# A change to a kernel

A Trainium2 kernel in Tile for eight cores. Each change is traced through the code before it is run; then its result is given, and at the end why.

## The inputs

From the reference program:

~~~python
kernel_name = 'mk_perceiver_d1_seqx_r2_eb7e4a'
~~~

The reference program's inputs, by name, type and shape, before any split over the cores:

~~~text
x: bfloat16 [8, 64, 512]
ctx_1024: bfloat16 [8, 1601, 512]
L0_xattn_Wq: bfloat16 [512, 512]
L0_xattn_bq: bfloat16 [512]
L0_xattn_Wkv: bfloat16 [512, 1024]
L0_xattn_bkv: bfloat16 [1024]
L0_xattn_Wproj: bfloat16 [512, 512]
L0_xattn_bproj: bfloat16 [512]
L0_attn_WQ: bfloat16 [16, 512, 64]
L0_attn_WK: bfloat16 [16, 512, 64]
L0_attn_WV_down: bfloat16 [16, 512, 64]
L0_attn_WV_up: bfloat16 [16, 64, 512]
L0_ffn_Wg: bfloat16 [512, 8]
L0_ffn_bg: bfloat16 [8]
L0_ffn_W1: bfloat16 [8, 512, 2048]
L0_ffn_b1: bfloat16 [8, 2048]
L0_ffn_W2: bfloat16 [8, 2048, 512]
L0_ffn_b2: bfloat16 [8, 512]
~~~

## The kernel

This version passes the check below.

~~~python
from concourse import mybir
import concourse.bass as bass
BF = mybir.dt.bfloat16
F32 = mybir.dt.float32
I32 = mybir.dt.int32
ALU = mybir.AluOpType
ACT = mybir.ActivationFunctionType
AX = mybir.AxisListType
GROUPS = [list(range(8))]
RANKS = ("core_a", "core_b", "hbm")
FMIN = -3.4028234663852886e38
LN_EXP_SET = 6
CAP = 256
DEN_LO, DEN_HI = 1e-30, 1e35
def input_shard_spec():
    return {
        "x": (RANKS, None, None),
        "ctx_1024": (RANKS, None, None),
        "L0_ffn_W1": (RANKS, None, None),
        "L0_ffn_W2": (RANKS, None, None),
        "L0_ffn_b1": (RANKS, None),
        "L0_ffn_b2": (RANKS, None),
    }
def kernel(tc, ins, outs):
    nc = tc.nc
    V, S, G, T, SP = nc.vector, nc.scalar, nc.gpsimd, nc.tensor, nc.sync
    KG = [(1536, 1, 65), (0, 4, 128), (512, 4, 128), (1024, 4, 128)]
    with (
        tc.tile_pool(name="one", bufs=1) as one,
        tc.tile_pool(name="work", bufs=2) as work,
        tc.tile_pool(name="ps_a", bufs=3, space=bass.MemoryType.PSUM) as psa,
        tc.tile_pool(name="ps_b", bufs=2, space=bass.MemoryType.PSUM) as psb,
        tc.tile_pool(name="ps_c", bufs=2, space=bass.MemoryType.PSUM) as psc,
        tc.tile_pool(name="ps_d", bufs=1, space=bass.MemoryType.PSUM) as psd,
    ):
        def sb(name, shape, dt=BF, tag=None):
            return one.tile(shape, dt, name=name, tag=tag or name)
        def wk_(name, shape, dt=BF):
            return work.tile(shape, dt, name=name, bufs=2 if name == "cT" else 1)
        def pa(shape, dt=F32):
            return psa.tile(shape, dt, name="pa")
        def pb(shape, dt=F32):
            return psb.tile(shape, dt, name="pb")
        def pc(shape, dt=F32):
            return psc.tile(shape, dt, name="pc")
        def after(a, b):
            tc.add_manual_dep(a.ins, b.ins.name, mybir.DependencyInfo(mybir.DependencyClass.NoSync, mybir.DependencyReason.DATA), reason="order")
        def row(ap):
            return ap.rearrange("(o c) -> o c", o=1)
        S.add_instruction(mybir.InstLoadActFuncSet(name=nc.get_next_instruction_name(), act_func_set_id=LN_EXP_SET, engine=mybir.EngineType.Activation, ins=[], outs=[]))
        av = psd.tile([128, 512], F32, name="av")
        line = [None]
        def kept(inst):
            if line[0] is not None:
                if line[0] is not True:
                    after(inst, line[0])
                line[0] = inst
        def mm(*args, **kw):
            kept(T.matmul(*args, **kw))
        def flp(*args):
            kept(T.transpose(*args))
        def keep_busy(n, to, rhs):
            for _ in range(n):
                mm(to[:, 0:rhs.shape[1]], wz[:], rhs, start=True, stop=True, skip_group_check=True)
        ctx = ins["ctx_1024"][0]
        Wkv = ins["L0_xattn_Wkv"].rearrange("(k p) c -> p k c", p=128)
        ctx_sb = [sb(f"ctx{g}", [kw, nt, 512]) for g, (_, nt, kw) in enumerate(KG)]
        def load_ctx(g):
            r0, nt, kw = KG[g]
            SP.dma_start(out=ctx_sb[g][:], in_=ctx[r0:r0 + nt * kw, :].rearrange("(p t) d -> p t d", t=nt))
        wk = sb("wk", [128, 4, 512])
        wv = sb("wv", [128, 4, 512])
        wq = sb("wq", [128, 4, 512])
        bqT = sb("bqT", [128, 4])
        x_sb = sb("x_sb", [64, 512])
        bpj = sb("bpj", [64, 512])
        load_ctx(0)
        for h in range(2):
            SP.dma_start(out=ctx_sb[1][:, 2 * h:2 * h + 2, :], in_=ctx[0:512, :].rearrange("(p t) d -> p t d", t=4)[:, 2 * h:2 * h + 2, :])
        SP.dma_start(out=x_sb[:], in_=ins["x"][0])
        for h in range(2):
            SP.dma_start(out=wk[:, :, 256 * h:256 * h + 256], in_=Wkv[:, :, 256 * h:256 * h + 256])
        SP.dma_start(out=wq[:], in_=ins["L0_xattn_Wq"].rearrange("(k p) c -> p k c", p=128))
        SP.dma_start(out=bqT[:], in_=ins["L0_xattn_bq"].rearrange("(m p) -> p m", p=128))
        SP.dma_start(out=wv[:], in_=Wkv[:, :, 512:1024])
        load_ctx(2)
        load_ctx(3)
        wp = sb("wp", [128, 4, 512])
        SP.dma_start(out=wp[:], in_=ins["L0_xattn_Wproj"].rearrange("(k p) c -> p k c", p=128))
        SP.dma_start(out=bpj[:], in_=row(ins["L0_xattn_bproj"]).to_broadcast([64, 512]))
        bvT = sb("bvT", [128, 4])
        SP.dma_start(out=bvT[:], in_=ins["L0_xattn_bkv"][512:1024].rearrange("(k p) -> p k", p=128))
        def headw(name, key):
            t = one.tile([128, 4, 16, 64], BF, name=name, tag=name)
            for k in range(4):
                SP.dma_start(out=t[:, k], in_=ins[key].rearrange("n (k p) d -> k p n d", k=4)[k])
            return t
        wU = sb("wU", [128, 8, 512])
        SP.dma_start(out=wU[:], in_=ins["L0_attn_WV_up"].rearrange("(q h) d e -> (h d) q e", h=2))
        wK = headw("wK", "L0_attn_WK")
        wQ = headw("wQ", "L0_attn_WQ")
        wD = headw("wD", "L0_attn_WV_down")
        wg = sb("wg", [128, 4, 8])
        SP.dma_start(out=wg[:], in_=ins["L0_ffn_Wg"].rearrange("(k p) e -> p k e", k=4))
        bg = sb("bg", [64, 8])
        SP.dma_start(out=bg[:], in_=row(ins["L0_ffn_bg"]).to_broadcast([64, 8]))
        w1 = sb("w1", [128, 4, 2048])
        SP.dma_start(out=w1[:], in_=ins["L0_ffn_W1"][0].rearrange("(k p) h -> p k h", k=4))
        b1 = sb("b1", [128, 16])
        SP.dma_start(out=b1[:], in_=ins["L0_ffn_b1"][0].rearrange("(p k) -> p k", k=16))
        b2 = sb("b2", [128, 512])
        SP.dma_start(out=b2[:], in_=ins["L0_ffn_b2"][0:1, :].to_broadcast([128, 512]))
        w2 = sb("w2", [128, 16, 512])
        SP.dma_start(out=w2[:], in_=ins["L0_ffn_W2"][0].rearrange("(p k) c -> p k c", k=16))
        wz = sb("wz", [128, 128])
        V.memset(wz[:], 0.0)
        ident = sb("ident", [128, 128])
        G.memset(ident[:], 0.0)
        G.affine_select(out=ident[:], in_=ident[:], compare_op=ALU.not_equal, fill=1.0, base=0, pattern=[[-1, 128]], channel_multiplier=1)
        qT = sb("qT", [128, 4, 64])
        eps = sb("eps", [128, 1], F32)
        G.memset(eps[:], 1e-5)
        va = []
        for g, (_, nt, kw) in enumerate(KG):
            t = sb(f"va{g}", [kw, nt, 16, 33])
            G.memset(t[:, :, :, 32:33], 1.0)
            va.append(t)
        def ln_stats(src, n, tag, behind_of):
            st = sb(tag + "_st", [n, 6], F32)
            after(V.bn_stats(out=st[:], in_=src), behind_of)
            mv = sb(tag + "_mv", [n, 2], F32)
            V.bn_aggr(out=mv[:], in_=st[:])
            return mv
        def rsqrt(out, src, bias=0.0):
            n = src.shape[0]
            S.activation(out, src, ACT.Ln, bias=eps[0:n])
            S.activation(out, out, ACT.Exp, scale=-0.5, bias=bias)
        xn1T = sb("xn1T", [128, 4, 64])
        def q_in():
            xps = pb([128, 4, 64], BF)
            for k in range(4):
                flp(xps[:, k, :], xn1[:, k * 128:(k + 1) * 128], ident[0:64, 0:64])
            V.tensor_copy(xn1T[:], xps[:])
        def q_proj():
            qps = pb([128, 4, 64])
            for m in range(4):
                for k in range(4):
                    mm(qps[:, m, :], wq[:, k, m * 128:(m + 1) * 128], xn1T[:, k, :], start=(m == 0 and k == 0), stop=(k == 3), skip_group_check=True)
            V.tensor_tensor(out=qT[:], in0=qps[:], in1=bqT[:].unsqueeze(2).to_broadcast([128, 4, 64]), op=ALU.add)
        scale = 32 ** -0.5
        kT = [sb(f"kT{g}", [128, 4, nt * kw]) for g, (_, nt, kw) in enumerate(KG)]
        marks = {}
        behind = []
        def scores(u, negmax=None):
            kw = KG[u[0][0]][2]
            n = len(u)
            pt = work.tile([128, 2, 1024], BF, name="pt", bufs=2)
            bank = [(pb, pc)[i // 2]([128, 2, 256]) for i in range(4)]
            for j, (g, t) in enumerate(u):
                for m in range(4):
                    for i in range(4):
                        hs = slice(32 * i, 32 * i + 32)
                        mm(bank[i][0:kw, j, m * 64:(m + 1) * 64], kT[g][hs, m, t * kw:(t + 1) * kw], qT[hs, m, :],
                                 start=(j == 0 and m == 0), stop=True, skip_group_check=True)
            for i in range(4):
                if negmax is not None:
                    sel, mT = negmax
                    for j in range(n):
                        for m in range(4):
                            mm(bank[i][0:kw, j, m * 64:(m + 1) * 64], sel[:, 2 * m + i // 2, 0:kw], mT[:, (i % 2) * 64:(i % 2) * 64 + 64], start=False, stop=True, skip_group_check=True)
                marks["act"] = S.activation(pt[0:kw, 0:n, i * 256:(i + 1) * 256], bank[i][0:kw, 0:n, :], ACT.Exp, scale=scale)
            return pt
        def attend(u, j, pt, first, last):
            g, t = u[j]
            kw = KG[g][2]
            for a in range(2):
                for i in range(4):
                    p = 4 * a + i
                    for h in range(2):
                        m = 2 * a + h
                        mm(av[64 * h:64 * h + 64, p * 33:p * 33 + 33], pt[0:kw, j, i * 256 + m * 64:i * 256 + m * 64 + 64], va[g][0:kw, t, 4 * m + i, :],
                           start=(first and p == 0), stop=last, skip_group_check=True)
        UNITS = [[(0, 0)]] + [[(g, t), (g, t + 1)] for g in (1, 2, 3) for t in (0, 2)]
        cTs = {}
        def flip(g, t, pool=pa, cp=V.tensor_copy):
            kw = KG[g][2]
            if g not in cTs:
                cTs[g] = wk_("cT", [128, 4, 4, 128])
            ps = pool([128, 4, 128], BF)
            for k in range(4):
                flp(ps[:, k, 0:kw], ctx_sb[g][:, t, k * 128:(k + 1) * 128], ident[0:kw, 0:kw])
            return cp(cTs[g][:, :, t, 0:kw], ps[:, :, 0:kw])
        def keys(g, between={}, pools=(pa, pa, pa, pa)):
            _, nt, kw = KG[g]
            n = nt * kw
            for m in range(4):
                between.get(m, lambda: None)()
                ps = pools[m]([128, 512])
                for k in range(4):
                    rhs = cTs[g][:, k, :, :].rearrange("p t c -> p (t c)")[:, 0:n]
                    mm(ps[:, 0:n], wk[:, k, m * 128:(m + 1) * 128], rhs, start=(k == 0), stop=(k == 3))
                (V.tensor_copy if m % 2 == 0 else S.copy)(kT[g][:, m, :], ps[:, 0:n])
        def values(g, t):
            kw = KG[g][2]
            ps = pa([128, 512])
            if (g, t) == UNITS[-1][-1]:
                for h, cp in enumerate((V.tensor_copy, S.copy)):
                    if h:
                        ps = pa([128, 256])
                    for k in range(4):
                        mm(ps[0:kw, 0:256], cTs[g][:, k, t, 0:kw], wv[:, k, 256 * h:256 * h + 256], start=(k == 0), stop=(k == 3))
                    cp(va[g][:, t, 8 * h:8 * h + 8, 0:32], ps[0:kw, 0:256].rearrange("p (h d) -> p h d", d=32))
                return
            for k in range(4):
                mm(ps[0:kw, :], cTs[g][:, k, t, 0:kw], wv[:, k, :], start=(k == 0), stop=(k == 3))
            marks["dve"] = V.tensor_copy(va[g][:, t, :, 0:32], ps[0:kw].rearrange("p (h d) -> p h d", d=32))
        line[0] = True
        keep_busy(22, av, wz[:])
        flip(0, 0)
        for t in range(4):
            flipped = flip(1, t, (pb, pc)[t // 2], (S.copy, V.tensor_copy)[t % 2])
        mv1 = ln_stats(x_sb[:], 64, "ln1", flipped)
        r1 = sb("r1", [64, 1], F32)
        rsqrt(r1[:], mv1[:, 1:2])
        xn1 = sb("xn1", [64, 512])
        V.tensor_scalar(out=xn1[:], in0=x_sb[:], scalar1=mv1[:, 0:1], scalar2=r1[:], op0=ALU.subtract, op1=ALU.mult)
        keys(1, {1: lambda: keys(0, {}, (pc, pc, pb, pb)), 2: q_in, 3: q_proj})
        def unit(n, last):
            u = UNITS[n]
            pt = scores(u)
            if n > 1:
                for j in range(len(UNITS[n - 1])):
                    attend(UNITS[n - 1], j, last, False, False)
            ahead = u[0][0] in (1, 2)
            final = ahead and u[-1][1] == 3
            for j, (g, t) in enumerate(u):
                if ahead and not (final and j):
                    flip(g + 1, t)
                    if final:
                        flip(g + 1, 3)
                values(g, t)
                if n == 1 and j == 0:
                    attend(UNITS[0], 0, last, True, False)
                if final and j == 0:
                    keys(g + 1)
            behind.append(dict(marks, pe=line[0]))
            return pt
        pt = None
        for n in range(len(UNITS) - 1):
            pt = unit(n, pt)
        ln8 = sb("ln8", [128, 1], F32)
        G.memset(ln8[:], -2.0794415416798357)
        identf = sb("identf", [128, 128], F32)
        G.tensor_copy(identf[:], ident[:])
        mean1 = sb("mean1", [128, 128])
        G.memset(mean1[:], 1.0 / 512)
        blk = sb("blk", [128, 128])
        G.memset(blk[:], 0.0)
        G.memset(blk[0:64, 0:64], 1.0)
        G.memset(blk[64:128, 64:128], 1.0)
        eye = sb("eye", [128, 64])
        maskT = sb("maskT", [128, 8, 64])
        G.memset(eye[:], 0.0)
        G.memset(maskT[:], 0.0)
        for h in range(2):
            hs = slice(64 * h, 64 * h + 64)
            G.affine_select(out=eye[hs], in_=eye[hs], compare_op=ALU.not_equal, fill=1.0, base=0, pattern=[[1, 64]], channel_multiplier=-1)
            G.affine_select(out=maskT[hs], in_=maskT[hs], compare_op=ALU.is_ge, fill=-1e30, base=0, pattern=[[0, 8], [-1, 64]], channel_multiplier=1)
        qk = sb("qk", [128, 8, 128])
        G.memset(qk[:], 0.0)
        iota8 = sb("iota8", [128, 8], F32)
        G.iota(iota8[:], pattern=[[1, 8]], base=0, channel_multiplier=0, allow_small_or_imprecise_dtypes=True)
        iotaC = sb("iotaC", [128, CAP])
        G.iota(iotaC[:], pattern=[[1, CAP]], base=1, channel_multiplier=0, allow_small_or_imprecise_dtypes=True)
        upto = sb("upto", [128, 128])
        G.memset(upto[:], 1.0)
        G.affine_select(out=upto[:], in_=upto[:], compare_op=ALU.is_ge, fill=0.0, base=0, pattern=[[1, 128]], channel_multiplier=-1)
        onesb = sb("onesb", [128, 128])
        G.memset(onesb[:], 1.0)
        pid = nc.gpsimd.partition_id()
        own = sb("own", [128, 4, 128])
        G.memset(own[:], 0.0)
        ido = ident[0:64, 0:64].rearrange("p (t q) -> p t q", t=4)
        G.tensor_copy(own[0:64, :, bass.ds(pid * 16, 16)], ido)
        pidf = sb("pidf", [128, 1], F32)
        G.tensor_copy(pidf[:], iota8[:, bass.ds(pid, 1)])
        def centre(w, n, tag, units, by=1.0):
            rm = sb(tag + "_rm", [128, n], F32)
            rmb = sb(tag + "_rmb", [128, n])
            for k in range(n):
                jk = wk_("cjunk", [128, 512])
                after(S.activation(jk[:], w[:, k, :], ACT.Identity, accum_out=rm[:, k:k + 1]), behind[units[k]]["act"])
            after(V.tensor_scalar(out=rm[:], in0=rm[:], scalar1=1.0 / 512, scalar2=None, op0=ALU.mult), behind[units[-1]]["dve"])
            V.tensor_scalar(out=rmb[:], in0=rm[:], scalar1=by, scalar2=None, op0=ALU.mult)
            for k in range(n):
                if by == 1.0:
                    V.tensor_scalar(out=w[:, k, :], in0=w[:, k, :], scalar1=rm[:, k:k + 1], scalar2=None, op0=ALU.subtract)
                else:
                    after(V.tensor_scalar(out=w[:, k, :], in0=w[:, k, :], scalar1=rm[:, k:k + 1], scalar2=by, op0=ALU.subtract, op1=ALU.mult), behind[4 + k // 4]["dve"])
            return w, rmb
        wpc, wpm = centre(wp, 4, "wp", [0, 0, 1, 1])
        wUc, wUm = centre(wU, 8, "wU", [1, 2, 2, 2, 3, 3, 4, 4], 1.0 / 16)
        xb = sb("xb", [64, 512], F32)
        G.tensor_tensor(out=xb[:], in0=x_sb[:], in1=bpj[:], op=ALU.add)
        mvb = ln_stats(xb[:], 64, "xb", behind[3]["dve"])
        V.tensor_scalar(out=xb[:], in0=xb[:], scalar1=mvb[:, 0:1], scalar2=None, op0=ALU.subtract)
        bw = pa([128, 8])
        for m in range(4):
            for k in range(4):
                mm(bw[:, m:m + 1], wpc[:, k, m * 128:(m + 1) * 128], bvT[:, k:k + 1], start=(m == 0 and k == 0), stop=True, skip_group_check=True)
        bws = sb("bws", [128, 4], F32)
        V.tensor_copy(bws[:], bw[:, 0:4])
        xrp = pa([128, 4, 64])
        for m in range(4):
            flp(xrp[:, m, :], xb[:, m * 128:(m + 1) * 128], identf[0:64, 0:64])
        xrT = sb("xrT", [128, 4, 64], F32)
        V.tensor_tensor(out=xrT[:], in0=xrp[:], in1=bws[:].unsqueeze(2).to_broadcast([128, 4, 64]), op=ALU.add)
        pt = unit(len(UNITS) - 1, pt)
        for j in range(2):
            attend(UNITS[-1], j, pt, False, j == 1)
        B4 = [128, 4, 64]
        B8 = [128, 8, 64]
        rec = sb("rec", [128, 8], F32)
        aoT = sb("aoT", [128, 2, 128])
        x1T = sb("x1T", B4, F32)
        x2T = sb("x2T", B4, F32)
        x2c = sb("x2c", [64, 512], F32)
        pay = sb("pay", [64, 280], F32)
        vd = sb("vd", B8)
        x1b = sb("x1b", B4)
        x2b = sb("x2b", B4)
        def bc(ap, n):
            return ap.unsqueeze(1).to_broadcast([ap.shape[0], n, ap.shape[1]])
        def cross_out(busy=None):
            ao = wk_("ao", [128, 8, 32])
            avv = av[:, 0:264].rearrange("p (g c) -> p g c", c=33)
            V.reciprocal(rec[:], avv[:, :, 32])
            for b in range(2):
                ps = slice(4 * b, 4 * b + 4)
                V.tensor_tensor(out=ao[:, ps], in0=avv[:, ps, 0:32], in1=rec[:, ps].unsqueeze(2).to_broadcast([128, 4, 32]), op=ALU.mult)
            if busy:
                busy(BUSY[0], wz[:])
            for b in range(2):
                aops = pa([128, 128], BF)
                flp(aops[:], ao[:, 4 * b:4 * b + 4, :].rearrange("p q d -> p (q d)"), ident[:])
                (V.tensor_copy, S.copy)[b](aoT[:, b, :], aops[:])
            if busy:
                busy(BUSY[1], wz[:])
            prj = pb(B4)
            for i in range(4):
                for m in range(4):
                    mm(prj[:, m, :], wpc[:, i, m * 128:(m + 1) * 128], aoT[:, i // 2, 64 * (i % 2):64 * (i % 2) + 64],
                       start=(i == 0 and m == 0), stop=(i == 3), skip_group_check=True)
            V.tensor_tensor(out=x1b[:], in0=prj[:], in1=xrT[:], op=ALU.add)
            V.tensor_tensor(out=x1T[:], in0=prj[:], in1=xrT[:], op=ALU.add)
        def mean_square(sq, out, cols):
            for k in range(4):
                mm(out, sq[:, k, :], cols, start=(k == 0), stop=(k == 3)) if cols.shape[1] == 1 else \
                    mm(out, cols, sq[:, k, :], start=(k == 0), stop=(k == 3))
        def headproj(w, ps, p0, p1, first=True):
            for pr in range(p0, p1):
                for k in range(4):
                    mm(ps[:, pr - p0, :], w[:, k, 2 * pr:2 * pr + 2, :].rearrange("p n d -> p (n d)"), x1b[:, k, :],
                       start=(first and pr == p0 and k == 0), stop=(k == 3), skip_group_check=True)
        def resid(r2):
            rp = wk_("rp", [128, 64], F32)
            G.tensor_scalar(out=rp[:], in0=r2[:], scalar1=1.0, scalar2=None, op0=ALU.add)
            dn = wk_("dn", B4, F32)
            G.tensor_tensor(out=dn[:], in0=x1T[:], in1=bc(rp[:], 4), op=ALU.mult)
            return dn
        def finish(dn, busy=None):
            dl = pa(B4)
            for pr in range(8):
                for m in range(4):
                    mm(dl[:, m, :], wUc[:, pr, m * 128:(m + 1) * 128], vd[:, pr, :], start=(pr == 0 and m == 0), stop=(pr == 7), skip_group_check=True)
            V.tensor_tensor(out=x2b[:], in0=dl[:], in1=dn[:], op=ALU.add)
            V.tensor_tensor(out=x2T[:], in0=dl[:], in1=dn[:], op=ALU.add)
            sq = wk_("csq", B4)
            S.activation(sq[:], x2b[:], ACT.Square)
            if busy:
                busy(BUSY[3], wz[:])
            xb = [pc([64, w, 128], BF) for w in (1, 3)]
            for m in range(4):
                flp(xb[m > 0][:, max(m - 1, 0), :], x2b[:, m, :], ident[:])
            lps = pa([64, 8])
            for k in range(4):
                mm(lps[:], x2b[:, k, :], wg[:, k, :], start=(k == 0), stop=(k == 3))
            vr = pa([64, 4])
            mean_square(sq, vr[:, 0:1], mean1[:, 0:1])
            fps = pa([64, 8])
            mm(fps[:], onesb[:, 0:64], okb[:], start=True, stop=True)
            r3 = wk_("r3", [64, 1], F32)
            rsqrt(r3[:], vr[:, 0:1])
            V.tensor_copy(pay[:, 272:280], fps[:])
            payb = pay[:, 0:256].bitcast(BF)
            lg = wk_("lg", [64, 8], F32)
            V.scalar_tensor_tensor(out=lg[:], in0=lps[:], scalar=r3[:], in1=bg[:], op0=ALU.mult, op1=ALU.add)
            S.activation(payb[:, 128:512], xb[1][:].rearrange("p a b -> p (a b)"), ACT.Copy, scale=r3[:])
            V.max(out=pay[:, 256:264], in_=lg[:])
            V.tensor_scalar(out=payb[:, 0:128], in0=xb[0][:].rearrange("p a b -> p (a b)"), scalar1=r3[:], scalar2=None, op0=ALU.mult)
            done = V.max_index(out=pay[:, 264:272].bitcast(mybir.dt.uint32), in_max=pay[:, 256:264], in_values=lg[:])
            xp = pb([64, 4, 128])
            for m in range(4):
                flp(xp[:, m, :], x2T[:, m, :], identf[:])
            after(V.tensor_copy(x2c[:], xp[:].rearrange("p a b -> p (a b)")), done)
        BUSY = (7, 4, 9, 10, 8, 10, 2)
        spare = pc([128, 512])
        def busy(n, rhs):
            keep_busy(n, spare, rhs)
        cross_out(busy)
        kS = sb("kS", B8)
        kq = sb("kq", B8)
        dT = sb("dT", B8)
        ex = sb("ex", B8)
        exf = ex[:].rearrange("p a b -> p (a b)")
        rq = sb("rq", [128, 1], F32)
        r2 = wk_("br", [128, 64], F32)
        H = [slice(0, 4), slice(4, 8)]
        sq2 = wk_("bsq", B4)
        S.activation(sq2[:], x1b[:], ACT.Square)
        busy(BUSY[2], wz[:])
        qps = [pa([128, 4, 64]) for _ in range(2)]
        headproj(wQ, qps[0], 0, 4)
        vps = pa([128, 64])
        mean_square(sq2, vps[:], mean1[:])
        rsqrt(r2[:], vps[:])
        rqj = sb("rqj", [128, 64], F32)
        V.scalar_tensor_tensor(out=rqj[:], in0=r2[:], scalar=0.125, in1=eye[:], op0=ALU.mult, op1=ALU.mult, accum_out=rq[:])
        headproj(wQ, qps[1], 4, 8)
        for i, cp in ((0, V.tensor_copy), (1, S.copy)):
            for h in range(2):
                hs = slice(64 * h, 64 * h + 64)
                cp(qk[hs, H[i], 64 * h:64 * h + 64], qps[i][hs])
        kps = [pb([128, 4, 64]) for _ in range(2)]
        for i in range(2):
            headproj(wK, kps[i], 4 * i, 4 * i + 4)
            V.tensor_tensor(out=kS[:, H[i], :], in0=kps[i][:], in1=bc(r2[:], 4), op=ALU.mult)
        sT = [pc([128, 4, 64]) for _ in range(2)]
        for i in range(2):
            mm(sT[i][:].rearrange("p a b -> p (a b)"), ident[:], maskT[:, H[i], :].rearrange("p a b -> p (a b)"), start=True, stop=True, skip_group_check=True)
        dps = av[:].rearrange("p (a b) -> p a b", b=64)
        headproj(wD, dps, 0, 4)
        for i in range(2):
            for pr in range(4 * i, 4 * i + 4):
                mm(sT[i][:, pr % 4, :], qk[:, pr, :], kS[:, pr, :], start=False, stop=True, skip_group_check=True)
            S.activation(ex[:, H[i], :], sT[i][:], ACT.Exp, scale=rq[:])
        for i in range(2):
            V.tensor_tensor(out=kq[:, H[i], :], in0=qps[i][:], in1=kS[:, H[i], :], op=ALU.mult)
        headproj(wD, dps[:, 4:8, :], 4, 8)
        V.tensor_tensor(out=dT[:], in0=dps, in1=bc(r2[:], 8), op=ALU.mult)
        dn = resid(r2)
        dg = pa([128, 4, 2])
        for i in range(4):
            mm(dg[:, i, :], kq[:, 2 * i:2 * i + 2, :].rearrange("p a b -> p (a b)"), blk[:, 63:65], start=(i == 0), stop=True, skip_group_check=True)
        dge = sb("dge", [128, 8], F32)
        S.activation(dge[:], dg[:].rearrange("p a b -> p (a b)"), ACT.Exp, scale=rq[:])
        d2 = pa([128, 4, 2])
        for i in range(4):
            mm(d2[:, i, :], exf[:, i * 128:(i + 1) * 128], blk[:, 63:65], start=(i == 0), stop=True, skip_group_check=True)
        rr = sb("rr", [128, 8], F32)
        V.reciprocal(rr[:], d2[:].rearrange("p a b -> p (a b)"))
        rrb = sb("rrb", [128, 8])
        V.tensor_tensor(out=rrb[:], in0=rr[:], in1=dge[:], op=ALU.mult)
        nps = pb(B8)
        spare = pb([128, 512])
        busy(BUSY[4], wz[:])
        for i in range(4):
            for h in range(2):
                mm(nps[64 * h:64 * h + 64, 2 * i:2 * i + 2, :].rearrange("p a b -> p (a b)"), rrb[:, 2 * i + h:2 * i + h + 1].to_broadcast([128, 64]), ident[:],
                   start=(i == 0), stop=True, skip_group_check=True)
        for h in (slice(0, 2), slice(2, 5), slice(5, 8)):
            vdi = V.tensor_tensor(out=vd[:, h, :], in0=nps[:, h, :], in1=dT[:, h, :], op=ALU.mult)
        junk = sb("junk", [128, 4, 64])
        zc = sb("zc", [128, 2], F32)
        for i in range(2):
            after(V.tensor_scalar(out=junk[:], in0=sT[i][:], scalar1=0.0, scalar2=0.0, op0=ALU.is_equal, op1=ALU.add, accum_out=zc[:, i:i + 1]), vdi)
        G.tensor_tensor(out=zc[:, 0:1], in0=zc[:, 0:1], in1=zc[:, 1:2], op=ALU.add)
        bad = sb("bad", [128, 3, 8], F32)
        for i, r in enumerate((rr, rec)):
            G.tensor_scalar(out=bad[:, i], in0=r[:], scalar1=1.0 / DEN_HI, scalar2=None, op0=ALU.is_ge)
            G.tensor_scalar(out=bad[:, 2], in0=r[:], scalar1=1.0 / DEN_LO, scalar2=None, op0=ALU.is_le)
            G.tensor_tensor(out=bad[:, i], in0=bad[:, i], in1=bad[:, 2], op=ALU.mult)
        G.tensor_tensor(out=bad[:, 1], in0=bad[:, 0], in1=bad[:, 1], op=ALU.mult)
        G.tensor_scalar(out=bad[:, 2, 0:1], in0=zc[:, 0:1], scalar1=0.0, scalar2=None, op0=ALU.is_equal)
        okb = sb("okb", [128, 8])
        G.tensor_scalar(out=okb[:], in0=bad[:, 1], scalar1=bad[:, 2, 0:1], scalar2=None, op0=ALU.mult)
        finish(dn, busy)
        ev = sb("ev", [128, 4, 280], F32)
        evb = ev[:, :, 0:256].bitcast(BF)
        m8 = ev[:, :, 256:264]
        i8 = ev[:, :, 264:266].bitcast(mybir.dt.uint32)
        chosen = sb("chosen", [128, 4, 2])
        s1 = chosen[:, :, 0]
        sel = sb("sel", [128, 4])
        p1 = sb("p1", [128, 4], F32)
        gate = sb("gate", [128, 4], F32)
        P = sb("P", [128, 4, CAP])
        Pg = sb("Pg", [128, 4, CAP])
        xg = sb("xg", [128, 4, CAP])
        hT = [sb(f"hT{i}", [128, 8, CAP], tag=f"ctx{i + 1}") for i in range(2)]
        x2n = sb("x2n", [128, 512])
        G.memset(x2n[64:128], 0.0)
        dl9 = sb("dl9", [128, 4, 8], F32)
        gj = sb("gj", [1, 1], F32)
        zz4 = sb("zz4", [128, 4], F32)
        gd = sb("gd", [128, 4], F32)
        def exchange():
            with tc.collective(replica_groups=GROUPS, shared_outs=[ev[:]], sems=1) as cc:
                inc = cc.remote_dma_broadcast_einops(ev[:], pay[:], remote_sem=cc.sems[0], repeat="R (t p) f -> S (R p) t f", sizes={"t": 4, "p": 16})
                cc.wait_inc(cc.sems[0], inc, acquire=[ev[:]])
        def route():
            V.tensor_scalar(out=chosen[:], in0=i8, scalar1=pidf[:], scalar2=None, op0=ALU.is_equal)
            marks["sel"] = V.tensor_tensor(out=sel[:], in0=chosen[:, :, 0], in1=chosen[:, :, 1], op=ALU.add)
            pos = pa([128, 4])
            for j in range(2):
                mm(pos[:], upto[:], chosen[:, :, j], start=(j == 0), stop=False, skip_group_check=True)
            for t in range(1, 4):
                for j in range(2):
                    mm(pos[:, t:4], onesb[:], chosen[:, 0:4 - t, j], start=False, stop=(t == 3 and j == 1), skip_group_check=True)
            marks["p1"] = V.tensor_tensor(out=p1[:], in0=pos[:], in1=sel[:], op=ALU.mult)
        def gates():
            after(V.tensor_tensor(out=dl9[:], in0=m8, in1=m8[:, :, 0:1].to_broadcast([128, 4, 8]), op=ALU.subtract), marks["sel"])
            S.activation(dl9[:], dl9[:], ACT.Exp)
            S.activation(gj[:], dl9[0:1, 0, 0:1], ACT.Gelu)
        def gates_end():
            after(V.tensor_reduce(out=zz4[:], in_=dl9[:], axis=AX.X, op=ALU.add), marks["p"])
            e2 = dl9[:, :, 1]
            V.tensor_scalar(out=gd[:], in0=e2, scalar1=1.0, scalar2=None, op0=ALU.add)
            V.scalar_tensor_tensor(out=gd[:], in0=zz4[:], scalar=1e-12, in1=gd[:], op0=ALU.mult, op1=ALU.max)
            V.reciprocal(gd[:], gd[:])
            after(V.tensor_tensor(out=gate[:], in0=sel[:], in1=s1, op=ALU.subtract), marks["p"])
            V.tensor_tensor(out=gate[:], in0=gate[:], in1=e2, op=ALU.mult)
            V.tensor_tensor(out=gate[:], in0=gate[:], in1=s1, op=ALU.add)
            V.tensor_tensor(out=gate[:], in0=gate[:], in1=gd[:], op=ALU.mult)
        def gather(p):
            for t in range(4):
                marks["p"] = V.tensor_scalar(out=P[:, t, :], in0=iotaC[:], scalar1=p[:, t:t + 1], scalar2=None, op0=ALU.is_equal)
            if line[0] is not None:
                busy(BUSY[6], w1[:, 0, 0:512])
            xps = [pb([128, 2, CAP]), pc([128, 1, CAP]), pc([128, 1, CAP])]
            for j, k0 in enumerate((0, 2)):
                for t in range(4):
                    for k in (k0, k0 + 1):
                        mm(xps[max(k - 1, 0)][:, k % 2 if k < 2 else 0, :], evb[:, t, k * 128:(k + 1) * 128], P[:, t, :],
                           start=(t == 0 and k != 1), stop=(t == 3), skip_group_check=True)
            S.copy(xg[:, 0:2, :], xps[0][:])
            V.tensor_copy(xg[:, 2:3, :], xps[1][:])
            S.copy(xg[:, 3:4, :], xps[2][:])
        def transposed(p, PT):
            for t in range(4):
                V.tensor_scalar(out=Pg[:, t, :], in0=iotaC[:], scalar1=p[:, t:t + 1], scalar2=gate[:, t:t + 1], op0=ALU.is_equal, op1=ALU.mult)
            for c in range(2):
                ps = pa([128, 4, 128], BF)
                for t in range(4):
                    T.transpose(ps[:, t, :], Pg[:, t, c * 128:(c + 1) * 128], ident[:])
                V.tensor_copy(PT[:, c, :, :], ps[:])
        def ffn1():
            for m in range(16):
                ps = (pb, pc)[m % 2]([128, CAP])
                for k in range(4):
                    T.matmul(ps[:], w1[:, k, m::16], xg[:, k, :], start=(k == 0), stop=(k == 3))
                S.activation(hT[m // 8][:, m % 8, :], ps[:], ACT.Gelu, bias=b1[:, m:m + 1])
        DH = [(0, 256), (256, 256)]
        def ffn2(y, dh, behind_of=None):
            c0, n = DH[dh]
            for c in range(2):
                ps = pc([128, n])
                for m in range(16):
                    T.matmul(ps[:], hT[m // 8][:, m % 8, c * 128:(c + 1) * 128], w2[:, m, c0:c0 + n], start=(m == 0), stop=(m == 15))
                out = V.tensor_tensor(out=y[:, c, :], in0=ps[:], in1=b2[:, c0:c0 + n], op=ALU.add)
                if c and behind_of is not None:
                    after(out, behind_of)
        def residual():
            mups = pa([64, 4])
            for i in range(4):
                mm(mups[:, 0:1], aoT[:, i // 2, 64 * (i % 2):64 * (i % 2) + 64], wpm[:, i:i + 1], start=(i == 0), stop=False)
            for k in range(4):
                mm(mups[:, 0:1], bvT[:, k:k + 1].to_broadcast([128, 64]), wpm[:, k:k + 1], start=False, stop=False)
            for pr in range(8):
                mm(mups[:, 0:1], vd[:, pr, :], wUm[:, pr:pr + 1], start=False, stop=(pr == 7))
            mu = wk_("mu", [64, 1], F32)
            V.tensor_tensor(out=mu[:], in0=mups[:, 0:1], in1=mvb[:, 0:1], op=ALU.add)
            V.tensor_scalar(out=x2n[0:64], in0=x2c[:], scalar1=mu[:], scalar2=None, op0=ALU.add)
        def moe(name, PTs, ys):
            n_pass = len(PTs)
            for i in range(n_pass):
                p = p1
                if i:
                    p = wk_("p2", [128, 4], F32)
                    V.tensor_scalar(out=p[:], in0=p1[:], scalar1=float(-CAP * i), scalar2=None, op0=ALU.add)
                gather(p)
                line[0] = None
                if not i:
                    gates_end()
                ffn1()
                transposed(p, PTs[i])
                if n_pass > 1:
                    for dh in range(2):
                        ffn2(ys[i][dh], dh)
            for dh, (c0, n) in enumerate(DH):
                if n_pass == 1:
                    ffn2(ys[0][dh], dh, marks["zr"] if dh else None)
                yy = one.tile([128, 4, n], BF, name=f"yy{dh}{name}", tag=f"yy{dh}")
                z = one.tile([64, n], BF, name=f"z{dh}{name}", tag=f"z{dh}")
                ps = [(pb, pa)[t % 2]([128, n]) for t in range(4)]
                if dh:
                    for t in range(4):
                        T.matmul(ps[t][:], own[:, t, :], x2n[:, c0:c0 + n], start=True, stop=False)
                for t in range(4):
                    for i in range(n_pass):
                        for c in range(2):
                            T.matmul(ps[t][:], PTs[i][:, c, t, :], ys[i][dh][:, c, :], start=(not dh and i == 0 and c == 0), stop=(i == n_pass - 1 and c == 1))
                for t in range(4):
                    marks["yy"] = (V.tensor_copy, S.copy)[t % 2](yy[:, t, :], ps[t][:])
                    if t == 2:
                        marks["yyv"] = marks["yy"]
                with tc.collective(replica_groups=GROUPS, shared_outs=[z[:]], shared_ins=[yy[:]], sems=1) as cc:
                    inc = cc.remote_dma_broadcast_einops(z[:], yy[:], remote_sem=cc.sems[0], reduce="R (S p) t n -> S (t p) n", op=ALU.add)
                    cc.wait_inc(cc.sems[0], inc, acquire=[z[:]], acquire_for_writing=[yy[:]])
                if not dh:
                    zr = one.tile([64, n], BF, name=f"zr{name}", tag="zr")
                    marks["zr"] = V.tensor_tensor(out=zr[:], in0=z[:], in1=x2n[0:64, 0:n], op=ALU.add)
                    z = zr
                fin = one.tile([64, 8, n], BF, name=f"fin{dh}{name}", tag=f"fin{dh}")
                with tc.collective(replica_groups=GROUPS, shared_outs=[fin[:]], sems=1, stream=1) as cc:
                    inc = cc.remote_dma_broadcast_einops(fin[:], z[:], remote_sem=cc.sems[0], repeat="R p f -> S p R f")
                    cc.wait_inc(cc.sems[0], inc, acquire=[fin[:]])
                SP.dma_start(out=outs[0][:, :, c0:c0 + n].rearrange("b p f -> p b f"), in_=fin[:])
        PT1 = sb("PT1", [128, 2, 4, 128])
        y1 = [sb(f"y1{dh}", [128, 2, n]) for dh, (_, n) in enumerate(DH)]
        exchange()
        residual()
        busy(BUSY[5], w1[:, 0, 0:512])
        route()
        gates()
        moe("a", [PT1], [y1])
        chk = sb("chk", [128, 64])
        i8f = sb("i8f", [128, 4, 2], F32)
        after(V.tensor_copy(i8f[:], i8), marks["p"])
        eq = [sb(f"eq{i}", [128, 4, 8]) for i in range(2)]
        for i in range(2):
            V.tensor_tensor(out=eq[i][:], in0=iota8[:].unsqueeze(1).to_broadcast([128, 4, 8]), in1=i8f[:, :, i:i + 1].to_broadcast([128, 4, 8]), op=ALU.is_equal)
        V.tensor_tensor(out=chk[:, 0:32].rearrange("p (t e) -> p t e", t=4), in0=eq[0][:], in1=eq[1][:], op=ALU.add)
        after(V.tensor_scalar(out=chk[:, 32:64].rearrange("p (t e) -> p t e", t=4), in0=ev[:, :, 272:280], scalar1=127.5, scalar2=10.0, op0=ALU.is_lt, op1=ALU.mult), marks["p"])
        cps = pa([1, 64])
        T.matmul(cps[:], onesb[:, 0:1], chk[:], start=True, stop=True)
        cn = sb("cn", [1, 9], F32)
        after(V.tensor_reduce(out=cn[:, 0:8], in_=cps[:, 0:32].rearrange("p (t e) -> p e t", t=4), axis=AX.X, op=ALU.add), marks["yyv"])
        after(V.tensor_reduce(out=cn[:, 8:9], in_=cps[:, 32:64], axis=AX.X, op=ALU.add), marks["yyv"])
        V.tensor_scalar(out=cn[:, 8:9], in0=cn[:, 8:9], scalar1=float(CAP), scalar2=None, op0=ALU.mult)
        cm = sb("cm", [1, 1], F32)
        V.tensor_reduce(out=cm[:], in_=cn[:], axis=AX.X, op=ALU.max)
        flag = sb("flag", [1, 1], I32)
        V.tensor_scalar(out=flag[:], in0=cm[:], scalar1=CAP + 0.5, scalar2=None, op0=ALU.is_gt)
        fv = nc.values_load(flag[0:1, 0:1], min_val=0, max_val=1)
        with tc.If(fv != 0):
            qb = wk_("qb", [128, 4, 256])
            V.memset(qb[:], 0.0)
            for j in range(4):
                V.tensor_copy(qb[32 * j:32 * j + 32, :, 64 * j:64 * j + 64], qT[32 * j:32 * j + 32])
            mx = wk_("mx", [128, 8], F32)
            mg = wk_("mg", [128, 8, 4], F32)
            for g, (_, nt, kw) in enumerate(KG):
                for p in range(8):
                    ps = pb([128, 512])
                    T.matmul(ps[:, 0:nt * kw], qb[:, p // 2, (p % 2) * 128:(p % 2) * 128 + 128], kT[g][:, p // 2, :], start=True, stop=True)
                    V.tensor_reduce(out=mg[:, p, g:g + 1], in_=ps[:, 0:nt * kw], axis=AX.X, op=ALU.max)
            V.tensor_reduce(out=mx[:], in_=mg[:], axis=AX.X, op=ALU.max)
            mps = pa([8, 128])
            T.transpose(mps[:], mx[:], identf[:])
            mT = wk_("mT", [128, 128])
            V.memset(mT[:], 0.0)
            V.tensor_scalar(out=mT[0:8], in0=mps[:], scalar1=-1.0, scalar2=None, op0=ALU.mult)
            se = wk_("se", [128, 8, 128])
            V.tensor_copy(se[:], ident[:, 0:8].unsqueeze(2).to_broadcast([128, 8, 128]))
            for u in UNITS:
                ptx = scores(u, (se, mT))
                for j in range(len(u)):
                    attend(u, j, ptx, u is UNITS[0], u is UNITS[-1] and j == 1)
            cross_out()
            sqe = wk_("bsq", B4)
            S.activation(sqe[:], x1b[:], ACT.Square)
            vpe = pa([128, 64])
            mean_square(sqe, vpe[:], mean1[:])
            s2 = wk_("br", [128, 64], F32)
            rsqrt(s2[:], vpe[:])
            G.memset(qk[:], 0.0)
            ke = pb(B8)
            headproj(wK, ke, 0, 8)
            for h in range(2):
                hs = slice(64 * h, 64 * h + 64)
                V.tensor_tensor(out=qk[hs, :, 64 * h:64 * h + 64], in0=ke[hs], in1=bc(s2[hs], 8), op=ALU.mult)
            qe = pb(B8)
            headproj(wQ, qe, 0, 8)
            V.tensor_tensor(out=kS[:], in0=qe[:], in1=bc(s2[:], 8), op=ALU.mult)
            sc = pc(B8)
            for pr in range(8):
                T.matmul(sc[:, pr, :], qk[:, pr, :], kS[:, pr, :], start=(pr == 0), stop=True, skip_group_check=True)
            de = pb(B8)
            headproj(wD, de, 0, 8)
            V.tensor_tensor(out=dT[:], in0=de[:], in1=bc(s2[:], 8), op=ALU.mult)
            tri = kq
            V.tensor_copy(tri[:], sc[:])
            for h in range(2):
                hs = slice(64 * h, 64 * h + 64)
                G.affine_select(out=tri[hs], in_=tri[hs], compare_op=ALU.is_ge, fill=0.0, base=0, pattern=[[0, 8], [1, 64]], channel_multiplier=-1)
            zz = one.tile(B8, F32, name="zz", tag="wk")
            V.tensor_scalar(out=zz[:], in0=tri[:], scalar1=0.0, scalar2=FMIN, op0=ALU.is_equal, op1=ALU.mult)
            V.tensor_tensor(out=tri[:], in0=tri[:], in1=zz[:], op=ALU.add)
            mz = wk_("mz", [128, 8], F32)
            V.tensor_reduce(out=mz[:], in_=tri[:], axis=AX.X, op=ALU.max)
            V.tensor_tensor(out=tri[:], in0=tri[:], in1=mz[:].unsqueeze(2).to_broadcast(B8), op=ALU.subtract)
            S.activation(tri[:], tri[:], ACT.Exp, scale=0.125)
            V.tensor_reduce(out=mz[:], in_=tri[:], axis=AX.X, op=ALU.add)
            V.reciprocal(mz[:], mz[:])
            V.tensor_tensor(out=tri[:], in0=tri[:], in1=bc(eye[:], 8), op=ALU.mult)
            V.tensor_tensor(out=ex[:], in0=tri[:], in1=mz[:].unsqueeze(2).to_broadcast(B8), op=ALU.mult)
            aps = pc(B8)
            T.matmul(aps[:].rearrange("p a b -> p (a b)"), blk[:], exf, start=True, stop=True)
            V.tensor_tensor(out=vd[:], in0=aps[:], in1=dT[:], op=ALU.mult)
            finish(resid(s2))
            PT2 = sb("PT2", [128, 2, 4, 128], tag="wq")
            y2 = [sb(f"y2{dh}", [128, 2, n]) for dh, (_, n) in enumerate(DH)]
            exchange()
            residual()
            route()
            gates()
            moe("b", [PT1, PT2], [y1, y2])
~~~

## The check

Each version is built for the chip and then run in the instruction-level simulator with its race detector on. The run must end, and the outputs must be finite and agree with the reference within bounds. A version can fail by a data race, a semaphore race, a deadlock, NaN or inf, wrong values, a read of memory that it has not written, or a refusal by the build. The simulator fills memory that was never written with NaN and refuses most reads of bytes that still belong to an earlier tile. Tile gives a tile its slot at its first write; tiles of one tag take their slots in the order in which the code first writes them, while other ready work may be reordered; a deadlock over slots is found when the kernel is built. The race detector takes semaphore waits and drains, with what follows from them, as order. Queue order serves between TensorE's matmuls and transposes, except in the row-tile case below; on another engine it does not order a compute instruction's write after an earlier compute instruction's read, whatever the distance. It also counts as data races, when nothing orders them, two engines on one PSUM bank and 32-partition quadrant, reads included; two matmuls from different row tiles of one tiling mode into one bank and quadrant; and two Pool instructions in which different Q7 cores both read or both write the same 16 partitions, the cores being counted from each operand's start partition. A wait on an engine's compute instruction covers its earlier compute instructions. Most reads of SBUF or PSUM bytes last written under another tensor's name are refused, padding included.

## Change 1, to the kernel above

~~~diff
--- before.py
+++ after.py
@@ -651,7 +651,7 @@
         cm = sb("cm", [1, 1], F32)
         V.tensor_reduce(out=cm[:], in_=cn[:], axis=AX.X, op=ALU.max)
         flag = sb("flag", [1, 1], I32)
-        V.tensor_scalar(out=flag[:], in0=cm[:], scalar1=CAP + 0.5, scalar2=None, op0=ALU.is_gt)
+        V.tensor_scalar(out=flag[:], in0=cm[:], scalar1=-1.0, scalar2=None, op0=ALU.is_gt)
         fv = nc.values_load(flag[0:1, 0:1], min_val=0, max_val=1)
         with tc.If(fv != 0):
             qb = wk_("qb", [128, 4, 256])
~~~

### Trace

1. The diff has one hunk. In `V.tensor_scalar(out=flag[:], in0=cm[:], scalar1=..., op0=ALU.is_gt)` the threshold goes from `CAP + 0.5` = 256.5 to -1.0. It touches `flag` [1,1] I32 and, through `fv`, whether `with tc.If(fv != 0)` runs. No shape, tag or emitted instruction changes.

2. What is `fv`? `cn[:, 0:8]` holds token counts per expert and `cn[:, 8:9]` a non-negative sum times 256, so `cm` >= 0 > -1. `flag` is 1, inside `min_val=0, max_val=1`. Every core computes 1, so all eight enter the block and its collectives have all partners. The question becomes whether the fallback is right when it runs.

3. Are its sources still alive? `qT`, `kT`, `va`, `wpc`, `wUc`, `xrT`, `mean1`, `blk`, `eye`, `okb` and `mvb` have private tags. Reused tags include `ctx1`/`ctx2` (`hT`), `wk` (`zz`, 2048 of 4096 bytes) and `wq` (`PT2`, 2048 bytes). The block never reads `ctx_sb`, `wk` or `wq`, and both new tiles are written fully before being read.

4. Maxima: `qb` is zeroed, then four 32-row diagonal blocks are copied. For p = 0, 3, 7 the slices are m = 0, 1, 3 with column halves 0, 1, 1. Each `mg[:, p, g:g+1]` is written for g = 0..3, so `mx` reads no unwritten byte. `mT` is zeroed and rows 0..7 get -max. In `scores`, `sel[:, 2 * m + i // 2, 0:kw]` picks row p = 2m + i//2, and columns `(i % 2) * 64` pick the head, which matches `qb`.

5. Could the K=128 matmul of `negmax` collide with the K=32 ones in the same bank? `bank[i]` receives only row tile i, then full-array matmuls. The detector's rule concerns different row tiles of one tiling mode; these are different modes, and the Trainium skill's tensor engine page has matmuls complete in program order. `start=False` then adds onto written bits, since `start` was set only at j=0, m=0. No collision follows from the printed lines.

6. `attend` reuses `av`, last holding `dps`, which `dT` has read. The first unit has p==0 `start` for both halves, clearing the four quadrants; the last is UNITS[-1], j=1. Unit 0 uses 65 rows of `ptx`, and exactly those are written.

7. Second attention: `sc[(h,j), pr, i]` is K_j·Q_i with both `s2` factors. The fast path masks with p - j >= 0, where p is the Q position; here `i - j >= 0` is kept: the same triangle. Its softmax sum runs over Q positions in both. `eye` keeps the diagonal and `blk` spreads it over d. The values agree.

8. Does `FMIN` hurt? `tri` is bf16, and 0 + FMIN may round to -inf. The diagonal keeps each row maximum finite, -inf minus finite stays -inf, and the Trainium skill's ScalarE page gives exp(-Inf) = 0. No inf - inf or 0·inf arises, because `tri` is multiplied by `eye` only after Exp. An intermediate -inf is a residual risk if it is checked on the way.

9. Second routing: `p2 = p1 - 256`. With counts at most 256, pass two has `P` and `Pg` zero, `xg` = 0, and `y2` finite from the biases; `PT2` zero makes its contribution 0. With larger counts pass two takes ranks 257..512, which is all 512 tokens. Pass one repeats the earlier result.

10. Are the outputs written twice without order? The first output DMA reads `fin0a`; `fin0b` shares tag `fin0` with one slot, so its collective waits for that DMA's completion. The second output DMA follows `cc.wait_inc`. That chain orders the two writes. `pay`, `ev` and `yy` are rewritten the same way: `pay` after the local broadcast has read it, `ev` behind `shared_outs`, `yy` behind `acquire_for_writing`. How the collective signals readiness is not printed.

11. Pool work: the two `affine_select` halves of `tri` start at 0 and 64 and touch disjoint partitions. `G.memset(qk[:])` is followed by Vector writes, which Tile orders.

12. Weighing: the block becomes live, and its arithmetic reproduces the ordinary result. The riskiest access is `FMIN` added into bf16 `tri`, closed by the finite diagonal and the Exp line. Second is the repeated exchange, closed by the `cc.wait_inc` lines. The forecast is a pass.

Verdict before the run: it passes the check (chance of passing: 75 in 100).

### Result

The version produced NaN or inf.

~~~text
concourse.bass_interp.WorkerFailure: Worker process crashed during simulation: 1 (exit code 1), 2 (exit code 1), 3 (exit code 1), 4 (exit code 1), 5 (exit code 1), 6 (exit code 1), 7 (exit code 1), 8 (exit code 1)
Worker 1 raised bass_rust.NonfiniteError: kq_1160 has 32256 nonfinite elements, 49.21875%
(The other workers' errors are in this exception's `raised`, and on stderr.)
~~~

## Trying a fix

Step 8 named this -inf as a residual risk. `kq_1160` is `tri`, bf16 `[128, 8, 64]`; its 32256 bad elements are 16 × 2016, the strictly masked triangles, or 49.21875% of 65536. The -1.0 threshold exposed it. `FMIN`, used only here, must stay finite in bf16.

~~~diff
--- before.py
+++ after.py
@@ -9,5 +9,5 @@
 GROUPS = [list(range(8))]
 RANKS = ("core_a", "core_b", "hbm")
-FMIN = -3.4028234663852886e38
+FMIN = -3.0e38
 LN_EXP_SET = 6
 CAP = 256
~~~

-3.0e38 rounds to a finite bf16 value, and subtracting an ordinary row maximum keeps it finite. After scale 0.125, `Exp` gives 0 there; a row of exact zeros still subtracts to 0 and stays uniform. No space, count or order changes. The remaining risk is what the stop hid: bf16 accuracy of `tri`, the second exchange and the two-pass expert code, none of which has yet completed in a run. Chance of passing: 81 in 100.

The patched version passed the check.

The run confirms that a finite sentinel removes the non-finite values, and that the second exchange and two-pass expert code then pass; the patched version was not run on a chip. The patch cures the fault and adds no order. It gives up the fp32 minimum, so a masked entry would outrank a kept score below -3.0e38. An F32 tile for `tri`, for instance under the tag `wv`, is another place to mend.

## Why change 1 failed

The rule comes from the message: the simulator raises `NonfiniteError` on an intermediate tensor, not only on an output. A sentinel must therefore be finite in the dtype of the tile that receives it; the largest finite bf16 is about 3.39e38. In the original kernel the untaken branch protected these lines.

On a chip this run would come out right and only the checker objects: each row's maximum is finite, -inf minus it stays -inf, and the Trainium skill's ScalarE page on activation LUTs gives exp(-Inf) = 0. That chip run is not run.

The trace in hindsight. Step 8 reached the cause and dismissed it. It wrote that "0 + FMIN may round to -inf" and left this as "a residual risk".

Two things were left unchecked. The rounding is certain, not possible: `def sb(name, shape, dt=BF, tag=None)` with `kq = sb("kq", B8)` fixes bf16, and the printed `FMIN` lies past the midpoint at which bf16 rounds to infinity. And the check lists NaN or inf among the ways a version fails, without limiting that to the outputs.

Step 12 then called the access closed "by the finite diagonal and the Exp line", which argues only for the final value. Even that needs a kept score other than exactly 0 in each row: the line with `op0=ALU.is_equal` gives `FMIN` to a zero on the diagonal too. With the printed `FMIN`, a row of exact zeros would meet -inf minus -inf, so step 8's "No inf - inf" does not hold for every input. The message's count, exactly the masked entries, shows no such row in the tile it reports. Counting the entries excluded by `ALU.is_ge` would have shown that nearly half the tile is affected in every run of the block.

Step 10's open question about how the collective signals readiness is not the failure: the patched version keeps those lines and passes.

To carry over. When a change makes a dormant branch run, check the dtype of every tile that receives a mask sentinel: an fp32-extreme value such as `FMIN` added into a bf16 tile becomes -inf, which this simulator rejects even where a later Exp would turn it into 0.
